# A change to a kernel

A Trainium2 kernel in raw Bass. Each change is traced through the code before it is run; then its result is given, and at the end why.

## The inputs

From the reference program:

~~~python
kernel_name = 'mk_vit_tower_d1_tok_img1024_r4_eba820'
~~~

The reference program's inputs, by name, type and shape:

~~~text
x: float32 [16, 3, 96, 96]
L0_tok_W: float32 [256, 768]
L0_tok_b: float32 [256]
L0_attn_proj_w: float32 [2, 256, 1024]
L0_attn_proj_b: float32 [2, 1024]
L0_attn_reto_w: float32 [2, 256, 256]
L0_attn_reto_b: float32 [2, 256]
L0_attn_ln1_g: float32 [2, 256]
L0_attn_ln1_b: float32 [2, 256]
L0_attn_ln2_g: float32 [2, 256]
L0_attn_ln2_b: float32 [2, 256]
L0_attn_ffn1_w: float32 [2, 256, 1024]
L0_attn_ffn1_b: float32 [2, 1024]
L0_attn_ffn2_w: float32 [2, 1024, 256]
L0_attn_ffn2_b: float32 [2, 256]
L0_attn_lnf_g: float32 [256]
L0_attn_lnf_b: float32 [256]
L0_ffn_clip_x: float32 [1]
L0_ffn_clip_down: float32 [1]
L0_ffn_w_gate: float32 [704, 256]
L0_ffn_w_up: float32 [704, 256]
L0_ffn_w_down: float32 [256, 704]
~~~

## The kernel

This version passes the check below. Parts that the changes do not touch are left out, as marked.

~~~python
from contextlib import ExitStack
import concourse.bass as bass
import numpy as np
from concourse import mybir
F32 = mybir.dt.float32
BF16 = mybir.dt.bfloat16
ALU = mybir.AluOpType
ACT = mybir.ActivationFunctionType
AX = mybir.AxisListType
P = 128
IMAGES, SEQ = 16, 36
TOKENS = IMAGES * SEQ
DIM = 256
DT = DIM // P
PATCH = 768
PT = PATCH // P
LAYERS = 2
HEADS = 16
HEAD_DIM = DIM // HEADS
FFN = 1024
FT = FFN // P
INNER = 704
IT = (INNER + P - 1) // P
TAIL = INNER - (IT - 1) * P
HALVES = 2
HALF = TOKENS // HALVES
GROUP_IMAGES = (3, 3, 2)
GROUP = 3 * SEQ
GROUP_TOKENS = [n * SEQ for n in GROUP_IMAGES]
GROUPS = len(GROUP_IMAGES)
QUADS = 4
PAIRS = HEADS // 2
SLOTS = HEADS // QUADS
QMAX = 127.0
ROUND = 1.5 * 2.0**23
EPS = 1e-5
TOK_PARTS = 3
TOK_PART = PT // TOK_PARTS
RING = 6
LANES = 96
BLOCKS = HALF // LANES
ADDENDS = [f"{n}_b{l}" for l in range(LAYERS) for n in ("reto", "ffn2")] + ["lnf_b"]
COLUMNS = [(n, DT) for n in ADDENDS] + [("tok_b", DT), ("pos", DT), ("lnf_g", DT), ("even", 1), ("odd", 1), ("eps", 1), ("eps_squared", 1),
           ("clip_x", 1), ("clip_down", 1)]
for _l in range(LAYERS):
    COLUMNS += [(f"{n}{_l}", w) for n, w in (("q_b", DT), ("k_b", DT), ("xo_b", DT), ("ln1_g", DT), ("ln1_b", DT),
                                            ("ln2_g", DT), ("ln2_b", DT), ("ffn1_b", FT))]
COLUMN_AT = {}
_at = 0
for _n, _w in COLUMNS:
    COLUMN_AT[_n] = _at
    _at += _w
N_COLUMNS = _at
LN_OUTER, LN_FINAL, LN_QUANT = 0, 2 * LAYERS + 1, 2 * LAYERS + 2
def layer_steps(l, before_last):
    ln1, ln2, after = 2 * l + 1, 2 * l + 2, 2 * l + 3
    a, b = range(HALVES)
    ln1_var = [("var", ln1, b)] if l else []
    outer_spread = [] if l else [("spread", LN_OUTER, b), ("lift", b)]
    final_mean = [("mean", LN_FINAL, a)] if after == LN_FINAL else []
    after_norm = [("square", LN_QUANT, a)] if after == LN_FINAL else [("affine", after, a)]
    return [
        ("q", l, a, 1), ("k", l, a, 1), ("v", l, a, 0), *ln1_var, ("scores", l, a, 0, 0),
        ("v", l, a, 1), ("scores", l, a, 0, 1), ("spread", ln1, b), ("affine", ln1, b), *outer_spread, ("v", l, a, 2),
        ("scores", l, a, 1, 0), ("xo", l, a, 0), ("retain", l, a, 0), ("scores", l, a, 1, 1), ("xo", l, a, 1),
        ("scores", l, a, 2, 0), ("q", l, b, 0), ("retain", l, a, 1), ("scores", l, a, 2, 1), ("k", l, b, 0),
        ("q", l, b, 1), ("retain", l, a, 2), ("k", l, b, 1), ("gate", l, a),
        ("scores", l, b, 0, 0), ("v", l, b, 0), ("reto", l, a, 0), ("scores", l, b, 0, 1), ("reto", l, a, 1),
        ("square", ln2, a), ("v", l, b, 1), ("scores", l, b, 1, 0), ("xo", l, b, 0), ("var", ln2, a),
        ("retain", l, b, 0), ("scores", l, b, 1, 1), ("v", l, b, 2), ("spread", ln2, a), ("affine", ln2, a),
        ("xo", l, b, 1), ("scores", l, b, 2, 0), ("ffn1", l, a, 0), ("retain", l, b, 1), ("scores", l, b, 2, 1),
        ("ffn1", l, a, 1), ("ffn1", l, a, 2), ("retain", l, b, 2), ("ffn1", l, a, 3), ("gate", l, b),
        ("ffn1", l, a, 4), ("reto", l, b, 0), ("reto", l, b, 1), ("square", ln2, b), ("ffn1", l, a, 5),
        ("ffn1", l, a, 6), ("ffn1", l, a, 7), ("var", ln2, b),
        ("ffn2", l, a, 0), ("spread", ln2, b), ("affine", ln2, b), ("ffn2", l, a, 1), ("square", after, a),
        ("ffn1", l, b, 0), ("ffn1", l, b, 1), ("ffn1", l, b, 2), ("var", after, a), *final_mean,
        ("ffn1", l, b, 3), ("ffn1", l, b, 4), ("spread", after, a), *after_norm,
        ("ffn1", l, b, 5), ("ffn1", l, b, 6), ("ffn1", l, b, 7), *before_last,
    ]
def build_schedule():
    a, b = range(HALVES)
    steps = [("tok", c, m, part) for c, m, part in ((a, 0, 0), (a, 0, 1), (a, 1, 0), (a, 1, 1), (b, 0, 0))]
    steps += [("mean", LN_OUTER, a), ("square", LN_OUTER, a), ("tok", b, 0, 1), ("tok", b, 1, 0),
              ("var", LN_OUTER, a), ("tok", b, 1, 1), ("spread", 1, a), ("affine", 1, a), ("spread", LN_OUTER, a),
              ("mean", LN_OUTER, b), ("square", LN_OUTER, b), ("centre",), ("lift", a),
              ("q", 0, a, 0), ("k", 0, a, 0), ("var", LN_OUTER, b)]
    for l in range(LAYERS - 1):
        steps += layer_steps(l, [("q", l + 1, a, 0), ("k", l + 1, a, 0)])
        steps += [("ffn2", l, b, 0), ("ffn2", l, b, 1), ("square", 2 * l + 3, b)]
    l = LAYERS - 1
    steps += layer_steps(l, [("turn", 0), ("turn", 1)])
    steps += [("var", LN_QUANT, a), ("ffn2", l, b, 0), ("turn", 2), ("turn", 3), ("turn", 4), ("turn", 5),
              ("spread", LN_QUANT, a), ("ffn2", l, b, 1), ("square", LN_FINAL, b), ("var", LN_FINAL, b),
              ("mean", LN_FINAL, b), ("spread", LN_FINAL, b), ("square", LN_QUANT, b), ("var", LN_QUANT, b),
              ("spread", LN_QUANT, b)]
    steps += [("max", 0), ("fit", 0)]
    for c in range(HALVES):
        for j in range(IT):
            steps += [("swi", c, j), ("up", c, j)]
            if (c, j) == (0, 1):
                steps += [("fit", 1)]
    steps += [("max", 1)]
    steps += [("down", c, m) for c in range(HALVES) for m in range(DT)]
    return steps
SCHEDULE = build_schedule()
CENTRE_AT = [("q", 0, 0, 0), ("ffn1", 0, 0, 3)]
_scores = [s for s in SCHEDULE if s[:2] == ("scores", LAYERS - 1)]
INNER_AT = {s: (i % 2, i // 2) for i, s in enumerate(_scores)}
DOWN_AT = {("ffn1", LAYERS - 1, 0, 5): 0, ("ffn1", LAYERS - 1, 0, 7): 1}
FILLS = {"max": 2, "retain": 0, "gate": 0, "affine": 0, "square": 0, "lift": 0, "fit": 0}
def drains(step):
    return 2 if step[0] in ("k", "v") or step[:2] in (("var", LN_OUTER), ("spread", LN_FINAL)) or step == ("turn", 5) else 1
def plan_ring():
    where, used, drained, at = {}, [0] * RING, [0] * RING, 0
    for step in SCHEDULE:
        fills = FILLS.get(step[0], 1)
        if step[0] == "scores":
            step, fills = step[:-1], QUADS if step[-1] == 0 else 0
        elif step[0] == "tok":
            step, fills = step[:-1], 1 if step[-1] == 0 else 0
        for n in range(fills):
            bank = at % RING
            at += 1
            used[bank] += 1
            where[step, n] = (bank, used[bank], drained[bank], drained[bank] + drains(step))
            drained[bank] += drains(step)
    return where
def tower_program(nc: bass.Bass, x_t, tok_w, columns, v_bias, decay, proj_w, reto_w, ffn1_w, ffn2_w,
                  w_gate, w_up, w_down, identity, out):
    ring = plan_ring()
    with ExitStack() as ctx:
        def sb(name, shape, dt=F32):
            return ctx.enter_context(nc.sbuf_tensor(name, shape, dt))
        def sem(name):
            return ctx.enter_context(nc.semaphore(name))
        bank = [ctx.enter_context(nc.psum_tensor(f"bank{i}", [P, 512], F32)) for i in range(RING)]
        retained = [ctx.enter_context(nc.psum_tensor(f"retained{t}", [P, 512], F32)) for t in range(DT)]
        patches = sb("patches", [P, HALVES, PT, HALF])
        tok_ws = sb("tok_ws", [P, PT, DIM])
        cols = sb("cols", [P, N_COLUMNS])
        v_bias_s = sb("v_bias_s", [P, LAYERS, DIM])
        decay_s = sb("decay_s", [GROUP, QUADS, SLOTS, GROUP])
        proj_s = sb("proj_s", [P, LAYERS, DT, 4 * DIM])
        reto_s = sb("reto_s", [P, LAYERS, DT, DIM])
        ffn1_s = sb("ffn1_s", [P, LAYERS, DT, FFN])
        ffn2_s = sb("ffn2_s", [P, LAYERS, FT, DIM])
        gate_up_s = sb("gate_up_s", [P, 2, IT, DIM])
        down_s = sb("down_s", [P, DT, INNER])
        ident = sb("ident", [P, P])
        ident16 = sb("ident16", [P, P], BF16)
        averager = sb("averager", [P, P])
        ones = sb("ones", [LANES, P])
        tok_bias = sb("tok_bias", [P, DT])
        addend_bias = sb("addend_bias", [P, len(ADDENDS), DT])
        addend_mean = sb("addend_mean", [P, LAYERS, DT + FT])
        k_even_bias = sb("k_even_bias", [P, LAYERS, DT])
        hidden = sb("hidden", [P, HALVES, DT, HALF])
        stream = sb("stream", [P, HALVES, DT, HALF])
        centred = sb("centred", [P, HALVES, DT, HALF])
        deviation = sb("deviation", [LANES, HALVES, 2, BLOCKS])
        table_call = sb("table_call", [LANES, BLOCKS])
        rstd = sb("rstd", [LANES, HALVES, 2, BLOCKS])
        gelu_s = sb("gelu_s", [P, HALVES, FT, HALF])
        rstd_diagonal = sb("rstd_diagonal", [LANES, HALVES, BLOCKS, LANES])
        normed = sb("normed", [P, HALVES, DT, HALF])
        outer_diagonal = gelu_s[0:LANES, :, 0].rearrange("p c (b n) -> p c b n", b=BLOCKS)
        squares = normed
        z = sb("z", [P, HALVES, DT, HALF])
        q_s = sb("q_s", [P, HALVES, DT, HALF])
        k_even = sb("k_even", [P, HALVES, DT, HALF])
        k_odd = sb("k_odd", [P, HALVES, DT, HALF])
        silu_xo = sb("silu_xo", [P, HALVES, DT, HALF])
        v_s = sb("v_s", [P, HALVES, GROUPS, PAIRS, 64])
        probs = sb("probs", [GROUP, 2, QUADS, SLOTS, GROUP])
        gated = z
        row_max = sb("row_max", [P, 2, IT])
        down_max = sb("down_max", [P, DT])
        w_scale = sb("w_scale", [P, 2, IT])
        w_inv = sb("w_inv", [P, 2, IT])
        down_scale = sb("down_scale", [P, DT])
        down_inv = sb("down_inv", [P, DT])
        gate_up_q = sb("gate_up_q", [P, 2, IT, DIM], BF16)
        down_q = sb("down_q", [P, DT, INNER], BF16)
        gate_up_t = (tok_ws[:].rearrange("p t m -> p (t m)").bitcast(BF16)[:, 0:2 * DT * INNER]
                     .rearrange("p (n t i) -> p n t i", n=2, t=DT))
        down_t = sb("down_t", [P, IT, DIM], BF16)
        clip_scale = sb("clip_scale", [P, 2])
        part_max = sb("part_max", [P, 2, HALVES * IT])
        lane_max = sb("lane_max", [P, 2])
        whole_max = sb("whole_max", [1, 2])
        act_scale = sb("act_scale", [P, 2])
        act_inv = sb("act_inv", [P, 2])
        gate_up_scale = sb("gate_up_scale", [P, 2, IT])
        out_scale = sb("out_scale", [P, DT])
        x_q = sb("x_q", [P, HALVES, DT, HALF], BF16)
        silu_g = sb("silu_g", [P, 2, HALF])
        h_mid = gelu_s[:, :, 0:IT]
        h_q = (v_s[:].rearrange("p c g h n -> p (c g h n)").bitcast(BF16)[:, 0:HALVES * IT * HALF]
               .rearrange("p (c j n) -> p c j n", c=HALVES, j=IT))
        out_s = centred
        final_centred, final_product, final_result = q_s, k_even, k_odd
        final_spread = patches[:, :, 0]
        filled = [sem(f"filled{i}") for i in range(RING)]
        drained = [sem(f"drained{i}") for i in range(RING)]
        loads = {n: sem(f"load_{n}") for n in
                 (["cols", "tok_w_rest", "v_bias", "decay", "ident", "gate", "up", "down_w"]
                  + [f"{w}{p}" for p in range(TOK_PARTS) for w in ("tok_w", "x0_", "x1_")]
                  + [f"{w}{l}" for l in range(LAYERS) for w in ("proj", "reto", "ffn1", "ffn2")])}
        def per_half(name):
            return [sem(f"{name}{c}") for c in range(HALVES)]
        constants_made = sem("constants_made")
        ident16_made = sem("ident16_made")
        tok_bias_made = sem("tok_bias_made")
        k_bias_made = sem("k_bias_made")
        v_zeroed = sem("v_zeroed")
        stats_zeroed = sem("stats_zeroed")
        addends_summed = sem("addends_summed")
        addends_scaled = sem("addends_scaled")
        addends_centred = [sem(f"addends_centred{l}") for l in range(LAYERS)]
        addend_bias_made = sem("addend_bias_made")
        diagonal_ready = per_half("diagonal_ready")
        squared = per_half("squared")
        rstd_ready = per_half("rstd_ready")
        affine_ready = per_half("affine_ready")
        residual_lifted = per_half("residual_lifted")
        final_scaled = per_half("final_scaled")
        final_multiplied = per_half("final_multiplied")
        final_added = per_half("final_added")
        final_made = per_half("final_made")
        residual_added = per_half("residual_added")
        retained_ready = sem("retained_ready")
        gated_ready = sem("gated_ready")
        rows_measured = sem("rows_measured")
        rows_scaled = sem("rows_scaled")
        rows_inverted = sem("rows_inverted")
        weights_rounded = sem("weights_rounded")
        weights_quantised = sem("weights_quantised")
        mid_zeroed = sem("mid_zeroed")
        clip_sigmoid = sem("clip_sigmoid")
        clip_scaled = sem("clip_scaled")
        parts_measured = sem("parts_measured")
        lanes_measured = sem("lanes_measured")
        act_scaled = sem("act_scaled")
        act_inverted = sem("act_inverted")
        products_scaled = sem("products_scaled")
        table_called = sem("table_called")
        x_clip_done = sem("x_clip_done")
        x_rounded = sem("x_rounded")
        x_quantised = sem("x_quantised")
        mid_clip_done = sem("mid_clip_done")
        mid_rounded = sem("mid_rounded")
        mid_quantised = sem("mid_quantised")
        stored = sem("stored")
        block = ctx.enter_context(nc.Block())
        def col(name, t=0, n=1):
            return cols[:, COLUMN_AT[name] + t:COLUMN_AT[name] + t + n]
        def wait_filled(eng, step, n=0):
            b, use, _, _ = ring[step, n]
            eng.wait_ge(filled[b], use)
            return b
        def wait_drained(eng, step, n=0):
            b, _, _, after = ring[step, n]
            eng.wait_ge(drained[b], after)
        def wait_norm_input(eng, n, c):
            if n == LN_OUTER:
                for m in range(DT):
                    wait_drained(eng, ("tok", c, m))
            else:
                eng.wait_ge(final_scaled[c], DT)
        def norm_source(n):
            return centred if n in (LN_OUTER, 1, LN_QUANT) else stream
        def norm_result(n):
            return stream if n == LN_OUTER else normed
        def group_columns(g):
            return slice(g * GROUP, g * GROUP + GROUP_TOKENS[g])
        def over_tiles(row):
            return row.unsqueeze(1).broadcast_to([P, DT, HALF])
        def rows(j):
            return P if j < IT - 1 else TAIL
        group_order = [s[1:] for s in SCHEDULE if s[0] == "retain"]
        halves_order = [s[1:] for s in SCHEDULE if s[0] == "gate"]
        @block.sync
        def _(sp):
            def load(name, to, source):
                sp.dma_start(to, source).then_inc(loads[name], 16)
# ... lines 286 to 315 left out
        def _(pool):
# ... lines 317 to 320 left out
            def centre_addend(l):
                pool.wait_ge(addends_scaled, l + 1)
                for i in range(DT + FT):
                    w = reto_s[:, l, i] if i < DT else ffn2_s[:, l, i - DT]
                    nc.gpsimd.tensor_scalar(w, w, addend_mean[:, l, i:i + 1], 1.0, ALU.add,
                                            ALU.mult).then_inc(addends_centred[l], 1)
            def quantise_inner(n, j):
                r, done = rows(j), 2 * j + n + 1
                pool.wait_ge(rows_inverted, 1)
                nc.gpsimd.tensor_scalar(gate_up_s[0:r, n, j], gate_up_s[0:r, n, j], w_inv[0:r, n, j:j + 1],
                                        ROUND, ALU.mult, ALU.add).then_inc(weights_rounded, 1)
                pool.wait_ge(weights_rounded, done)
                nc.gpsimd.tensor_scalar(gate_up_q[0:r, n, j], gate_up_s[0:r, n, j], -ROUND, 1.0,
                                        ALU.add, ALU.mult).then_inc(weights_quantised, 1)
            def quantise_down(t):
                pool.wait_ge(rows_inverted, 2)
                nc.gpsimd.tensor_scalar(down_s[:, t], down_s[:, t], down_inv[:, t:t + 1], ROUND,
                                        ALU.mult, ALU.add).then_inc(weights_rounded, 1)
                pool.wait_ge(weights_rounded, 2 * IT + t + 1)
                nc.gpsimd.tensor_scalar(down_q[:, t], down_s[:, t], -ROUND, 1.0, ALU.add,
                                        ALU.mult).then_inc(weights_quantised, 1)
            def lift(c):
                wait_drained(pool, ("mean", LN_OUTER, c))
                for t in range(DT):
                    nc.gpsimd.tensor_scalar(hidden[:, c, t], hidden[:, c, t], col("lnf_b", t), 1.0, ALU.add,
                                            ALU.mult).then_inc(residual_lifted[c], 1)
                wait_drained(pool, ("spread", 1, c))
                wait_drained(pool, ("spread", LN_OUTER, c))
                wait_drained(pool, ("centre",))
                i = ADDENDS.index("lnf_b")
                for t in range(DT):
                    nc.gpsimd.tensor_scalar(centred[:, c, t], centred[:, c, t], addend_bias[:, i, t:t + 1], 1.0,
                                            ALU.add, ALU.mult).then_inc(residual_lifted[c], 1)
            def add_final_norm(step):
                _, _, c = step
                pool.wait_ge(final_scaled[c], DT)
                wait_drained(pool, step)
                nc.gpsimd.tensor_tensor(final_result[:, c], z[:, c], over_tiles(final_spread[:, c]),
                                        ALU.mult).then_inc(final_made[c], 1)
                pool.wait_ge(final_made[c], 1)
                nc.gpsimd.tensor_tensor(stream[:, c], final_result[:, c], hidden[:, c],
                                        ALU.add).then_inc(residual_added[c], 1)
            for step in SCHEDULE:
                if step[0] == "lift":
                    lift(step[1])
                if step[:2] == ("spread", LN_FINAL):
                    add_final_norm(step)
                if step == ("centre",):
# ... lines 369 to 377 left out
        def _(act):
            act.wait_ge(loads["cols"], 16)
            nc.scalar.activation(clip_scale[:], col("clip_x", 0, 2), ACT.Sigmoid).then_inc(clip_sigmoid, 1)
            def tok(step):
                _, c, m, part = step
                if part == 0:
                    return
                step = step[:-1]
                act.wait_ge(tok_bias_made, 1)
                b = wait_filled(act, step)
                nc.scalar.activation(hidden[:, c, m], bank[b][:, 0:HALF], ACT.Identity,
                                     bias=tok_bias[:, m:m + 1]).then_inc(drained[b], 1)
# ... lines 390 to 404 left out
            def var(step):
                _, n, c = step
                b = wait_filled(act, step)
                mean_square = bank[b][0:LANES, 0:BLOCKS]
                if n == LN_OUTER:
                    nc.scalar.activation(deviation[:, c, 0], mean_square, ACT.Sqrt, scale=1.0 + EPS,
                                         bias=col("eps_squared")[0:LANES]).then_inc(drained[b], 1)
                nc.scalar.activation(deviation[:, c, int(n == LN_OUTER)], mean_square, ACT.Sqrt,
                                     bias=col("eps")[0:LANES]).then_inc(drained[b], 1)
                if (n, c) == (LN_QUANT, 1):
                    wait_drained(act, step)
                    nc.scalar.activation(table_call[:], deviation[:, c, 0], ACT.Silu).then_inc(table_called, 1)
            def affine(step):
                _, n, c = step
                name, l = f"ln{2 - n % 2}", (n - 1) // 2
                wait_drained(act, ("spread", n, c))
                for t in range(DT):
                    nc.scalar.activation(z[:, c, t], normed[:, c, t], ACT.Identity, scale=col(f"{name}_g{l}", t),
                                         bias=col(f"{name}_b{l}", t)).then_inc(affine_ready[c], 1)
            def spread(step):
                _, n, c = step
                if n == LN_FINAL:
                    b = wait_filled(act, step)
                    act.wait_ge(drained[b], ring[step, 0][2] + 1)
                    nc.scalar.activation(final_spread[:, c], bank[b][:, 0:HALF], ACT.Copy).then_inc(drained[b], 1)
            def q(step):
                _, l, c, t = step
                b = wait_filled(act, step)
                nc.scalar.activation(q_s[:, c, t], bank[b][:, 0:HALF], ACT.Identity,
                                     bias=col(f"q_b{l}", t)).then_inc(drained[b], 1)
            def k(step):
                _, l, c, t = step
                act.wait_ge(k_bias_made, LAYERS)
                b = wait_filled(act, step)
                nc.scalar.activation(k_even[:, c, t], bank[b][:, 0:HALF], ACT.Identity, scale=col("even"),
                                     bias=k_even_bias[:, l, t:t + 1]).then_inc(drained[b], 1)
            def xo(step):
                _, l, c, t = step
                b = wait_filled(act, step)
                nc.scalar.activation(silu_xo[:, c, t], bank[b][:, 0:HALF], ACT.Silu,
                                     bias=col(f"xo_b{l}", t)).then_inc(drained[b], 1)
            def ffn1(step):
                _, l, c, j = step
                b = wait_filled(act, step)
                nc.scalar.activation(gelu_s[:, c, j], bank[b][:, 0:HALF], ACT.Gelu,
                                     bias=col(f"ffn1_b{l}", j)).then_inc(drained[b], 1)
# ... lines 451 to 463 left out
            def swi(step):
                _, c, j = step
                i, r = c * IT + j, rows(j)
                act.wait_ge(products_scaled, 1)
                if i >= 2:
                    wait_drained(act, ("up", (i - 2) // IT, (i - 2) % IT))
                b = wait_filled(act, step)
                nc.scalar.activation(silu_g[0:r, i % 2], bank[b][0:r, 0:HALF], ACT.Silu,
                                     scale=gate_up_scale[0:r, 0, j:j + 1]).then_inc(drained[b], 1)
            def fit(step):
                c = step[1]
                for t in range(DT):
                    act.wait_ge(x_rounded, DT * c + t + 1)
                    nc.scalar.activation(x_q[:, c, t], normed[:, c, t], ACT.Copy,
                                         bias=-ROUND).then_inc(x_quantised, 1)
            def quantise_mid(step):
                if step == ("max", 1):
                    for i in range(HALVES * IT):
                        c, j = divmod(i, IT)
                        act.wait_ge(mid_rounded, i + 1)
                        nc.scalar.activation(h_q[:, c, j], h_mid[:, c, j], ACT.Copy,
                                             bias=-ROUND).then_inc(mid_quantised, 1)
            parts = {"tok": tok, "square": square, "var": var, "spread": spread, "affine": affine, "q": q, "k": k, "xo": xo,
                     "ffn1": ffn1, "turn": turn, "swi": swi, "fit": fit, "max": quantise_mid}
            for step in SCHEDULE:
# ... lines 489 to 491 left out
        def _(dve):
# ... lines 493 to 501 left out
            def mean(step):
                _, n, c = step
                source, to = (hidden, centred) if n == LN_OUTER else (z, final_centred)
                wait_norm_input(dve, n, c)
                b = wait_filled(dve, step)
                nc.vector.tensor_tensor(to[:, c], source[:, c], over_tiles(bank[b][:, 0:HALF]),
                                        ALU.subtract).then_inc(drained[b], 1)
            def var(step):
                _, n, c = step
                dve.wait_ge(loads["ident"], 16)
                wait_drained(dve, step)
                places = 2 if n == LN_OUTER else 1
                nc.vector.reciprocal(rstd[:, c, 0:places], deviation[:, c, 0:places]).then_inc(rstd_ready[c], 1)
                dve.wait_ge(rstd_ready[c], max(1, n))
                for i, diagonal in enumerate((rstd_diagonal, outer_diagonal) if n == LN_OUTER else (rstd_diagonal,)):
                    nc.vector.tensor_tensor(
                        diagonal[:, c], ident[0:LANES, 0:LANES].unsqueeze(1).broadcast_to([LANES, BLOCKS, LANES]),
                        rstd[:, c, i].unsqueeze(2).broadcast_to([LANES, BLOCKS, LANES]),
                        ALU.mult).then_inc(diagonal_ready[c], 1)
            def spread(step):
                _, n, c = step
                b = wait_filled(dve, step)
# ... lines 524 to 540 left out
            def measure_addend(l):
                dve.wait_ge(loads[f"reto{l}"], 16)
                nc.vector.tensor_reduce(addend_mean[:, l, 0:DT], reto_s[:, l], AX.X,
                                        ALU.add).then_inc(addends_summed, 1)
                dve.wait_ge(loads[f"ffn2{l}"], 16)
                nc.vector.tensor_reduce(addend_mean[:, l, DT:DT + FT], ffn2_s[:, l], AX.X,
                                        ALU.add).then_inc(addends_summed, 1)
                dve.wait_ge(addends_summed, 2 * (l + 1))
                nc.vector.tensor_scalar(addend_mean[:, l], addend_mean[:, l], -1.0 / DIM, None,
                                        ALU.mult).then_inc(addends_scaled, 1)
            def centre(step):
                b = wait_filled(dve, step)
                nc.vector.tensor_tensor(
                    addend_bias[:],
                    col(ADDENDS[0], 0, DT * len(ADDENDS)).rearrange("p (v t) -> p v t", t=DT),
                    bank[b][:, 0:len(ADDENDS)].unsqueeze(2).broadcast_to([P, len(ADDENDS), DT]),
                    ALU.subtract).then_inc(drained[b], 1)
            def k(step):
                _, l, c, t = step
                b = wait_filled(dve, step)
                dve.wait_ge(drained[b], ring[step, 0][2] + 1)
                nc.vector.tensor_scalar(k_odd[:, c, t], bank[b][:, 0:HALF],
                                        col(f"k_b{l}", t), col("odd"),
                                        ALU.add, ALU.mult).then_inc(drained[b], 1)
            def v(step):
                _, l, c, g = step
                n = GROUP_TOKENS[g]
                dve.wait_ge(loads["v_bias"], 16)
                dve.wait_ge(v_zeroed, c + 1)
                b = wait_filled(dve, step)
                products = bank[b][0:n, 0:DIM].rearrange("p (h o d) -> p h o d", o=2, d=HEAD_DIM)
                bias = v_bias_s[0:n, l].rearrange("p (h o d) -> p h o d", o=2, d=HEAD_DIM)
                for odd in range(2):
                    at = 3 * HEAD_DIM * odd
                    nc.vector.tensor_tensor(v_s[0:n, c, g, :, at:at + HEAD_DIM], products[:, :, odd],
                                            bias[:, :, odd], ALU.add).then_inc(drained[b], 1)
            def scores(step):
                _, l, c, g, last = step
                if not last:
# ... lines 580 to 591 left out
            def gate(step):
                _, l, c = step
                dve.wait_ge(retained_ready, GROUPS * (halves_order.index((l, c)) + 1))
                for t in range(DT):
                    wait_drained(dve, ("xo", l, c, t))
                    nc.vector.tensor_tensor(gated[:, c, t], retained[t][:, 0:HALF], silu_xo[:, c, t],
                                            ALU.mult).then_inc(gated_ready, 1)
            def add_to_stream(step):
                kind, l, c, m = step
                wait_drained(dve, ("centre",))
                i = ADDENDS.index(f"{kind}_b{l}")
                b = wait_filled(dve, step)
                nc.vector.scalar_tensor_tensor(out=stream[:, c, m], in0=bank[b][:, 0:HALF],
                                               scalar=addend_bias[:, i, m:m + 1], in1=stream[:, c, m],
                                               op0=ALU.add, op1=ALU.add).then_inc(drained[b], 1)
# ... lines 607 to 665 left out
            def fit(step):
                c = step[1]
                for t in range(DT):
                    nc.vector.tensor_scalar(normed[:, c, t], normed[:, c, t], act_inv[:, 0:1], QMAX,
                                            ALU.mult, ALU.min).then_inc(x_clip_done, 1)
                for t in range(DT):
                    dve.wait_ge(x_clip_done, DT * c + t + 1)
                    nc.vector.tensor_scalar(normed[:, c, t], normed[:, c, t], -QMAX - 1.0, ROUND,
                                            ALU.max, ALU.add).then_inc(x_rounded, 1)
            def measure_mid(c, j):
                wait_drained(dve, ("up", c, j))
                nc.vector.tensor_reduce(part_max[:, 1, c * IT + j:c * IT + j + 1], h_mid[:, c, j], AX.X,
                                        ALU.max, apply_absolute_value=True).then_inc(parts_measured, 1)
# ... lines 679 to 692 left out
            def down(step):
                _, c, m = step
                dve.wait_ge(products_scaled, 2)
                dve.wait_ge(residual_added[c], 1)
                b = wait_filled(dve, step)
                nc.vector.scalar_tensor_tensor(out=out_s[:, c, m], in0=bank[b][:, 0:HALF],
                                               scalar=out_scale[:, m:m + 1], in1=stream[:, c, m],
                                               op0=ALU.mult, op1=ALU.add).then_inc(drained[b], 1)
            parts = {"mean": mean, "var": var, "spread": spread, "centre": centre, "k": k, "v": v, "scores": scores,
                     "gate": gate, "reto": add_to_stream, "ffn2": add_to_stream, "max": quantise, "fit": fit, "up": up,
                     "down": down}
# ... lines 704 to 711 left out
        def _(pe):
            def empty_bank(step, n=0):
                b, _, before, _ = ring[step, n]
                if before:
                    pe.wait_ge(drained[b], before)
                return b
            def product(step, weights, moving, m=P):
                b = empty_bank(step)
                n = moving[0].shape[-1]
                for i, (w, x) in enumerate(zip(weights, moving)):
                    mm = nc.tensor.matmul(bank[b][0:m, 0:n], w, x, start=(i == 0),
                                          stop=(i == len(weights) - 1))
                mm.then_inc(filled[b], 1)
            def tile(t):
                return slice(t * P, (t + 1) * P)
# ... lines 727 to 740 left out
            def mean(step):
                _, n, c = step
                pe.wait_ge(constants_made, 1)
                wait_norm_input(pe, n, c)
                source = hidden if n == LN_OUTER else z
                product(step, [averager[:]] * DT, [source[:, c, t] for t in range(DT)])
            def var(step):
                _, n, c = step
                b = empty_bank(step)
                pe.wait_ge(squared[c], DT * max(1, n))
                for i in range(BLOCKS):
                    for t in range(DT):
                        mm = nc.tensor.matmul(bank[b][0:LANES, i:i + 1], squares[:, c, t, i * LANES:(i + 1) * LANES],
                                              averager[:, 0:1], start=(t == 0), stop=(t == DT - 1))
                mm.then_inc(filled[b], 1)
            def spread(step):
                _, n, c = step
                b = empty_bank(step)
                pe.wait_ge(constants_made, 2)
                pe.wait_ge(diagonal_ready[c], {LN_OUTER: 2, 1: 1}.get(n, n + 1))
                diagonal = outer_diagonal if n == LN_OUTER else rstd_diagonal
                mm = nc.tensor.matmul(bank[b][:, 0:HALF], ones[:],
                                      diagonal[:, c].rearrange("p b n -> p (b n)"), start=True, stop=True)
                mm.then_inc(filled[b], 1)
            def centre(step):
                pe.wait_ge(loads["cols"], 16)
                biases = col(ADDENDS[0], 0, DT * len(ADDENDS)).rearrange("p (v t) -> p t v", t=DT)
                product(step, [averager[:]] * DT, [biases[:, t] for t in range(DT)])
            def projection(step):
                kind, l, c, t = step
                at = {"q": 0, "k": 1, "xo": 3}[kind] * DIM + t * P
                pe.wait_ge(loads[f"proj{l}"], 16)
                pe.wait_ge(affine_ready[c], DT * (2 * l + 1))
                product(step, [proj_s[:, l, k, at:at + P] for k in range(DT)], [z[:, c, k] for k in range(DT)])
            def v(step):
                _, l, c, g = step
                product(step, [z[:, c, k, group_columns(g)] for k in range(DT)],
                        [proj_s[:, l, k, 2 * DIM:3 * DIM] for k in range(DT)], GROUP_TOKENS[g])
            def scores(step):
                _, l, c, g, t = step
                n, at = GROUP_TOKENS[g], group_columns(g)
                if g == 0:
                    wait_drained(pe, ("q", l, c, t))
                    wait_drained(pe, ("k", l, c, t))
                banks = [empty_bank(("scores", l, c, g), r) for r in range(QUADS)] if t == 0 else \
                    [ring[("scores", l, c, g), r][0] for r in range(QUADS)]
                for odd, keys in enumerate((k_even, k_odd)):
                    for r in range(QUADS):
# ... lines 789 to 792 left out
                        if t == DT - 1 and odd:
                            mm.then_inc(filled[banks[r]], 1)
            def retain(step):
                _, l, c, g = step
                n, at, i = GROUP_TOKENS[g], group_columns(g), group_order.index((l, c, g))
                half = halves_order.index((l, c))
                wait_drained(pe, ("v", l, c, g))
                for r in range(QUADS):
                    wait_drained(pe, ("scores", l, c, g), r)
                if g == 0 and half:
                    pe.wait_ge(gated_ready, DT * half)
# ... lines 804 to 811 left out
            def reto(step):
                _, l, c, m = step
                pe.wait_ge(addends_centred[l], DT)
                pe.wait_ge(gated_ready, DT * (halves_order.index((l, c)) + 1))
                product(step, [reto_s[:, l, k, tile(m)] for k in range(DT)], [gated[:, c, k] for k in range(DT)])
            def ffn1(step):
                _, l, c, j = step
                pe.wait_ge(loads[f"ffn1{l}"], 16)
                pe.wait_ge(affine_ready[c], DT * (2 * l + 2))
                product(step, [ffn1_s[:, l, k, tile(j)] for k in range(DT)], [z[:, c, k] for k in range(DT)])
            def ffn2(step):
                _, l, c, m = step
                pe.wait_ge(addends_centred[l], DT + FT)
                for j in range(FT):
                    wait_drained(pe, ("ffn1", l, c, j))
                product(step, [ffn2_s[:, l, j, tile(m)] for j in range(FT)], [gelu_s[:, c, j] for j in range(FT)])
# ... lines 828 to 846 left out
            def whole_max_rows(step):
                _, w = step
                pe.wait_ge(lanes_measured, w + 1)
                b = empty_bank(step, 0)
                nc.tensor.matmul(bank[b][0:1, 0:P], lane_max[:, w:w + 1], ident[:], start=True,
                                 stop=True).then_inc(filled[b], 1)
                wait_drained(pe, step, 0)
                pe.wait_ge(constants_made, 2)
                b = empty_bank(step, 1)
                nc.tensor.matmul(bank[b][:, 0:1], ones[0:1], whole_max[:, w:w + 1], start=True,
                                 stop=True).then_inc(filled[b], 1)
            def gate_or_up(step):
                kind, c, j = step
                n, r = int(kind == "up"), rows(j)
                b = empty_bank(step)
                for k in range(DT):
                    pe.wait_ge(x_quantised, DT * c + k + 1)
                    wait_drained(pe, ("turn", n * DT + k))
                    mm = nc.tensor.matmul(bank[b][0:r, 0:HALF], gate_up_t[:, n, k, j * P:j * P + r],
                                          x_q[:, c, k], start=(k == 0), stop=(k == DT - 1))
                mm.then_inc(filled[b], 1)
            def down(step):
                _, c, m = step
                wait_drained(pe, ("turn", 4))
                wait_drained(pe, ("turn", 5))
                b = empty_bank(step)
                for j in range(IT):
                    if m == 0:
                        pe.wait_ge(mid_quantised, IT * c + j + 1)
                    mm = nc.tensor.matmul(bank[b][:, 0:HALF], down_t[0:rows(j), j, tile(m)],
                                          h_q[0:rows(j), c, j], start=(j == 0), stop=(j == IT - 1))
                mm.then_inc(filled[b], 1)
            parts = {"tok": tok, "mean": mean, "var": var, "spread": spread, "centre": centre, "q": projection, "k": projection, "xo": projection,
                     "v": v, "scores": scores, "retain": retain, "reto": reto, "ffn1": ffn1, "ffn2": ffn2,
                     "turn": turn, "max": whole_max_rows, "swi": gate_or_up, "up": gate_or_up, "down": down}
            for step in SCHEDULE:
                if step[0] in parts:
                    parts[step[0]](step)
def position_vector():
    d = DIM // 2
    w = np.power(10000.0, (2.0 * np.arange(d) / d).astype(np.float32).astype(np.float64)).astype(np.float32)
    w = w.astype(np.float64)
    return np.stack([np.sin(w), np.cos(w)], axis=1).reshape(-1).astype(np.float32)
def decay_masks():
    gamma = (1.0 - 2.0 ** (-5.0 - np.arange(HEADS, dtype=np.float32))).astype(np.float32)
    at = np.arange(GROUP)
    ahead = at[None, :] - at[:, None]
    seen = (ahead >= 0) & (at[None, :] // SEQ == at[:, None] // SEQ)
    masks = np.where(seen[None], gamma.astype(np.float64)[:, None, None] ** np.maximum(ahead, 0)[None], 0.0)
    masks = masks.reshape(DT, QUADS, 2, GROUP, GROUP).transpose(3, 1, 0, 2, 4)
    return np.ascontiguousarray(masks.reshape(GROUP, QUADS, SLOTS, GROUP).astype(np.float32))
def feature_tiles(w, *lead):
    t = w.shape[-2] // P
    w = w.reshape(*w.shape[:-2], t, P, w.shape[-1])
    return np.ascontiguousarray(np.moveaxis(w, -2, 0))
def kernel(**inputs):
# ... lines 903 to 936 left out
    args = [nc.dram_tensor(k, v.shape, F32, kind="ExternalInput").ap() for k, v in arrays.items()]
    out = nc.dram_tensor("out_dram", (P, HALVES, DT, HALF), F32, kind="ExternalOutput").ap()
# ... lines 939 to 942 left out
~~~

## The check

Each version is built for the chip and then run in the instruction-level simulator with its race detector on. The run must end, and the outputs must be finite and agree with the reference within bounds. A version can fail by a data race, a semaphore race, a deadlock, NaN or inf, wrong values, a read of memory that it has not written, or a refusal by the build. The simulator fills memory that was never written with NaN and refuses most reads of bytes that still belong to an earlier tile. The race detector takes semaphore waits and drains, with what follows from them, as order. Queue order serves between TensorE's matmuls and transposes, except in the row-tile case below; on another engine it does not order a compute instruction's write after an earlier compute instruction's read, whatever the distance. It also counts as data races, when nothing orders them, two engines on one PSUM bank and 32-partition quadrant, reads included; two matmuls from different row tiles of one tiling mode into one bank and quadrant; and two Pool instructions in which different Q7 cores both read or both write the same 16 partitions, the cores being counted from each operand's start partition. A wait on an engine's compute instruction covers its earlier compute instructions. Most reads of SBUF or PSUM bytes last written under another tensor's name are refused, padding included.

## Change 1, to the kernel above

~~~diff
--- before.py
+++ after.py
@@ -60,10 +60,10 @@
     final_mean = [("mean", LN_FINAL, a)] if after == LN_FINAL else []
     after_norm = [("square", LN_QUANT, a)] if after == LN_FINAL else [("affine", after, a)]
     return [
-        ("q", l, a, 1), ("k", l, a, 1), ("v", l, a, 0), *ln1_var, ("scores", l, a, 0, 0),
-        ("v", l, a, 1), ("scores", l, a, 0, 1), ("spread", ln1, b), ("affine", ln1, b), *outer_spread, ("v", l, a, 2),
-        ("scores", l, a, 1, 0), ("xo", l, a, 0), ("retain", l, a, 0), ("scores", l, a, 1, 1), ("xo", l, a, 1),
-        ("scores", l, a, 2, 0), ("q", l, b, 0), ("retain", l, a, 1), ("scores", l, a, 2, 1), ("k", l, b, 0),
+        ("q", l, a, 1), ("k", l, a, 1), ("v", l, a, 0), *ln1_var, ("v", l, a, 1), ("scores", l, a, 0, 0),
+        ("v", l, a, 2), ("spread", ln1, b), ("affine", ln1, b), *outer_spread, ("scores", l, a, 0, 1),
+        ("xo", l, a, 0), ("scores", l, a, 1, 0), ("xo", l, a, 1), ("retain", l, a, 0), ("scores", l, a, 1, 1),
+        ("q", l, b, 0), ("scores", l, a, 2, 0), ("retain", l, a, 1), ("scores", l, a, 2, 1), ("k", l, b, 0),
         ("q", l, b, 1), ("retain", l, a, 2), ("k", l, b, 1), ("gate", l, a),
         ("scores", l, b, 0, 0), ("v", l, b, 0), ("reto", l, a, 0), ("scores", l, b, 0, 1), ("reto", l, a, 1),
         ("square", ln2, a), ("v", l, b, 1), ("scores", l, b, 1, 0), ("xo", l, b, 0), ("var", ln2, a),
~~~

### Trace

1. The single hunk edits `layer_steps`, so it applies to l=0 and l=1.
 - Line 1: `("v", l, a, 1)` moves ahead of `("scores", l, a, 0, 0)`.
 - Line 2: `("v", l, a, 2)`, the `ln1` spread, the affine and `*outer_spread` now stand between `scores 0,0` and `scores 0,1`.
 - Line 3: `xo 0` precedes `scores 1,0`, and `xo 1` and `retain 0` sit between `scores 1,0` and `scores 1,1`.
 - Line 4: `q b 0` precedes `scores 2,0`.
 
 Touched: the six ring banks, `filled` and `drained`, and the per-engine order of PE and DVE. Shapes and operands stay the same.

2. Ring rule. `plan_ring` hands out `bank = at % RING` with RING = 6. A scores pair takes `QUADS` = 4 banks at its first half and 0 at its second. The `filled` increment of those banks comes only under `if t == DT - 1 and odd:`, that is, in the second half. A scores bank therefore cannot be reported full until PE reaches `("scores", ..., 1)`, so at most 6 - 4 = 2 other fills can stand between the halves. The old order had one fill there (`v a 1`). Does the new order keep within two?

3. Count from the start of the schedule, `at` values:
 - tok a0, a1, b0 take 0, 1, 2; mean a takes 3; tok b1 takes 4; var outer a takes 5.
 - spread 1 a takes 6; spread outer a takes 7; mean b takes 8; centre takes 9.
 - q a0 takes 10; k a0 takes 11; var outer b takes 12.
 - Layer 0: q a1 takes 13, k a1 takes 14, v a0 takes 15 (bank 3). `ln1_var` is empty for l=0.
 - v a1 takes 16 (bank 4). `scores 0,0` takes 17 to 20, which are banks 5, 0, 1, 2.
 - v a2 takes 21 (bank 3); spread ln1 b takes 22 (bank 4); affine takes none.
 - `outer_spread` for l=0 is `[("spread", LN_OUTER, b), ("lift", b)]`. Spread is not in `FILLS`, so it takes 23, which is bank 5.
 
 That is three fills, and the third lands on the scores bank r=0.

4. Semaphore values on bank 5. Its users are var outer a (2 drains, by `step[:2] in (("var", LN_OUTER), ...)`), k a0 (2 drains), scores r=0 (1 drain), then spread outer b. So the spread's `before` is 2 + 2 + 1 = 5. PE `spread` begins with `b = empty_bank(step)`, whose line is `pe.wait_ge(drained[b], before)`, so PE waits for `drained[5] >= 5`. Only 4 have been delivered by the earlier users.

5. Could the fifth increment arrive anyway? It belongs to the scores consumer. DVE's `scores` has `if not last:` and its body is left out. The bank's third `filled` increment, however, comes from PE's `scores 0,1`, which PE issues only after this spread, since PE walks `SCHEDULE` in order and a wait blocks its queue. DVE is held too: its `spread` does `b = wait_filled(dve, step)` for the outer spread before its own `scores 0,1`. No later step on bank 5 can be reached to add to `drained[5]`. PE waits on the scores drain, which waits on a PE instruction behind the wait. The cycle is closed.

6. The two fills before it do not block by themselves. v a2 on bank 3 needs the drains of v a0, which DVE gives. spread ln1 b on bank 4 needs v a1's drains, also from DVE. Its input `diagonal_ready[b]` comes from DVE's var outer b, which is fed by a PE fill at 12. PE does reach the outer spread.

7. Layer 1: `outer_spread` is empty, so v a2 and spread ln1 b are exactly two fills between the halves, which fits. `scores 1,0` to `1,1` holds only xo 1, because `retain` fills 0. `scores 2,0` to `2,1` holds only retain 1. These orders do not close a cycle on the ring.

8. Data order of the moved steps: v a1 and v a2 write separate `v_s[..., g]` slots and have their own ring waits. q b 0 still follows the ln1 affine of half b, under `affine_ready[c]`. Retain 0 stays after v a0 and `scores 0,1`. Nothing earlier than the stall shows a missing wait. Parts of `scores` and `spread` on DVE and of `retain` on PE are left out, but the printed PE lines settle the cycle.

9. Weighing: the certain fault is PE in layer 0, standing at `drained[5] >= 5` with 4 delivered, while the missing drain depends on `("scores", 0, a, 0, 1)` behind it. It holds on every schedule, since all of it is fixed queue order. The forecast is that the run stops there with PE, DVE and the rest waiting on each other.

Verdict before the run: it deadlocks (chance of passing: 2 in 100).

### Result

The version deadlocked.

~~~text
DeadlockException: Deadlock detected!
simulate(): machine quiescent with 9 timeline(s) still parked — deadlock:
  Core 0: PE waits for ACT, ACT waits for PE.
  Core 0: PE is stuck at I-1262 (EventSemaphore, just before kernel.py:762): drained5 (Sem111) is 4 and must be >= 5. ACT I-247 (Activation, kernel.py:444) would add 1, but comes 1 instruction after I-245, where ACT is stuck; 34 more instructions would add to it.
  Core 0: ACT is stuck at I-245 (Activation, kernel.py:444): filled0 (Sem100) is 3 and must be >= 5. PE I-1271 (Matmult, kernel.py:790) would add 1, but comes 8 instructions after I-1262, where PE is stuck; 31 more instructions would add to it.
  Core 0: PL is stuck at I-120 (EventSemaphore, just before kernel.py:352): drained5 (Sem111) is 4 and must be >= 6. ACT I-247 (Activation, kernel.py:444) would add 1, but comes 1 instruction after I-245, where ACT is stuck; 34 more instructions would add to it.
  Core 0: DVE is stuck at I-599 (TensorTensor, kernel.py:534): filled5 (Sem105) is 2 and must be >= 4. PE I-1263 (Matmult, kernel.py:762) would add 1, but comes 1 instruction after I-1262, where PE is stuck; 31 more instructions would add to it.
  Core 0: SP is stuck at I-80 (DMACopy, kernel.py:313): drained3 (Sem109) is 6 and must be >= 39. ACT I-265 (Activation, kernel.py:412) would add 1, but comes 12 instructions after I-2
~~~

## Trying a fix

Steps 3 to 5 found it: PE's stop at I-1262, `drained5` at 4 and needed at 5, is the outer spread reusing scores bank 5. DVE waits at I-599 for that spread's `filled5` >= 4. Moving `*outer_spread` behind `("scores", l, a, 0, 1)` leaves two fills between the halves.

~~~diff
--- before.py
+++ after.py
@@ -62,5 +62,5 @@
     return [
         ("q", l, a, 1), ("k", l, a, 1), ("v", l, a, 0), *ln1_var, ("v", l, a, 1), ("scores", l, a, 0, 0),
-        ("v", l, a, 2), ("spread", ln1, b), ("affine", ln1, b), *outer_spread, ("scores", l, a, 0, 1),
+        ("v", l, a, 2), ("spread", ln1, b), ("affine", ln1, b), ("scores", l, a, 0, 1), *outer_spread,
         ("xo", l, a, 0), ("scores", l, a, 1, 0), ("xo", l, a, 1), ("retain", l, a, 0), ("scores", l, a, 1, 1),
         ("q", l, b, 0), ("scores", l, a, 2, 0), ("retain", l, a, 1), ("scores", l, a, 2, 1), ("k", l, b, 0),
~~~

Fills 21 and 22 take banks 3 and 4 between the halves; the outer spread keeps fill 23 on bank 5, but now PE has issued the second half first. Later pairs hold no ring fill except `xo` 1. Fill numbers stay unchanged, and `lift` still follows both spreads. The remaining risk is a left-out wait, in DVE `scores` or `spread`, that relied on the old order of the moved steps; none is apparent. Chance of passing: 90 in 100.

The patched version passed the check.

The patch cures the fault and keeps the change but for the outer spread's place between the halves. The run does not prove every order, and the patched version was not run on a chip. The forecast's "Later pairs hold no ring fill except `xo` 1" is false: in half b, `v` b 0 and `reto` a 0 stand inside the first pair. Moving `("v", l, a, 2)` behind `("scores", l, a, 0, 1)` instead would also leave two fills, untested.

## Why change 1 failed

The rule comes from the code: `plan_ring` takes four of six banks at a pair's first half, and `filled` rises only under `if t == DT - 1 and odd:`, so two fills at most may stand before the second half. Before the change, `("v", l, a, 1)` alone stood there, with `*outer_spread` behind the second half. The engines synchronise only through semaphores, so a chip would hang too (not run).

The trace in hindsight. Steps 2 to 5 decided it, and they hold: the two-fill limit, the count to bank 5 and the unmet wait. Step 5 rested on the left-out body of DVE's `scores` for who adds the fifth drain. The message names ACT I-247 instead, likely `xo` of tile 1, also on bank 5 (`at` 29), so the scores drain as the missing one comes from the code. The printed `drained3` of 6 (1 + 1 + 2 + 2) confirms step 6 for v a2. Step 7 looked at half a alone; half b's first two pairs already hold two fills each, and the patched version passed with them.

To carry over. When a step list that feeds a fixed bank ring is reordered, count the fills between a multi-bank step's reservation and the step that reports those banks full, including conditional entries such as those for layer 0 alone. They must not exceed the banks left over.
